# Second pass of the mixer: the place of the feed-forward down-projection and of the closing layer norm in the software pipeline

A Trainium2 kernel in raw Bass, reviewed for correctness before it was run.

## The reference

~~~python
import numpy as np
import jax
import jax.numpy as jnp
def _softmax(x, axis=-1):
    return jax.nn.softmax(x, axis=axis)
def _gelu(x):
    return jax.nn.gelu(x, approximate=True)
def _silu(x):
    return jax.nn.silu(x)
def _sigmoid(x):
    return jax.nn.sigmoid(x)
def _layernorm(x, axis=-1, eps=1e-05):
    m = jnp.mean(x, axis=axis, keepdims=True)
    v = jnp.var(x, axis=axis, keepdims=True)
    return (x - m) / jnp.sqrt(v + eps)
def _scatter_add(tgt, idx, src, axis=0):
    return tgt.at[idx].add(src)
def _segment_sum(src, seg, n):
    return jax.ops.segment_sum(src, seg, n)
kernel_name = 'mk_gps_d1_gnn_r8_1dfabd'
def setup_inputs(seed: int=0):
    np.random.seed(seed)
    _w = jnp.asarray
    def _rec_inputs():
        import jax
        import jax.numpy as jnp
        _gk = jax.random.key(seed)
        x = -0.0003713 + 1 * jax.random.normal(jax.random.fold_in(_gk, 1), (6250, 256), jnp.float32)
        _s = jax.random.randint(jax.random.fold_in(_gk, 2), (50000,), 0, 6250, jnp.int32)
        _d = jax.random.randint(jax.random.fold_in(_gk, 3), (50000,), 0, 6250, jnp.int32)
        _loop = jnp.arange(6250, dtype=jnp.int32)
        src = jnp.concatenate([_s, _d, _loop])
        dst = jnp.concatenate([_d, _s, _loop])
        _o = jnp.argsort(dst, stable=True)
        src = src[_o]
        dst = dst[_o]
        edge_attr_64 = -5.16925e-05 + 1.00005 * jax.random.normal(jax.random.fold_in(_gk, 12), (106250, 64), jnp.float32)
        return (x, src, dst, edge_attr_64)
    x, src, dst, edge_attr_64 = _rec_inputs()
    def _L0_gnn_setup():
        import jax, jax.numpy as jnp
        import numpy as np
        N = 6250
        E = 200000
        IN_F = 256
        EDGE_F = 64
        HALF = IN_F // 2
        BASE = IN_F + HALF
        OUT_F = 256
        NEG_SLOPE = 0.01
        key = jax.random.key(seed)
        ks = jax.random.split(key, 10)
        x = jax.random.normal(ks[0], (N, IN_F), dtype=jnp.float32)
        edge_index = jax.random.randint(ks[1], (2, E), 0, N, dtype=jnp.int64)
        edge_attr = jax.random.normal(ks[2], (E, EDGE_F), dtype=jnp.float32)
        batch = jnp.sort(jax.random.randint(ks[3], (N,), 0, 512, dtype=jnp.int64))
        W_edge = jax.random.normal(ks[4], (EDGE_F, HALF), dtype=jnp.float32) * 0.05
        b_edge = jnp.zeros((HALF,), dtype=jnp.float32)
        W_conv = jax.random.normal(ks[5], (BASE, OUT_F), dtype=jnp.float32) * 0.05
        b_conv = jnp.zeros((OUT_F,), dtype=jnp.float32)
        W_res = jax.random.normal(ks[6], (BASE, OUT_F), dtype=jnp.float32) * 0.05
        b_res = jnp.zeros((OUT_F,), dtype=jnp.float32)
        return {'x': x, 'edge_index': edge_index, 'edge_attr': edge_attr, 'batch': batch, 'W_edge': W_edge, 'b_edge': b_edge, 'W_conv': W_conv, 'b_conv': b_conv, 'W_res': W_res, 'b_res': b_res}
    _L0_gnn_all = _L0_gnn_setup()
    _L0_gnn_in = {k: v for k, v in _L0_gnn_all.items() if k in ('W_edge', 'b_edge', 'W_conv', 'b_conv', 'W_res', 'b_res')}
    del _L0_gnn_all
    def _L0_mix_setup():
        import jax, jax.numpy as jnp
        import numpy as np
        D_MODEL = 256
        NHEAD = 8
        D_HEAD = D_MODEL // NHEAD
        DIM_FF = 1024
        B, L = (4, 2048)
        LN_EPS = 1e-05
        def _layernorm(x, g, b):
            mu = jnp.mean(x, axis=-1, keepdims=True)
            var = jnp.mean((x - mu) ** 2, axis=-1, keepdims=True)
            return (x - mu) * jax.lax.rsqrt(var + LN_EPS) * g + b
        def _phi(x):
            return jnp.where(x > 0, x + 1.0, jnp.exp(x))
        key = jax.random.key(seed)
        ks = jax.random.split(key, 16)
        s_in = 1.0 / np.sqrt(D_MODEL)
        s_ff = 1.0 / np.sqrt(DIM_FF)
        inp = {'x': jax.random.normal(ks[0], (B, L, D_MODEL), dtype=jnp.float32), 'Wq': jax.random.normal(ks[1], (D_MODEL, D_MODEL), dtype=jnp.float32) * s_in, 'bq': jnp.zeros((D_MODEL,), jnp.float32), 'Wk': jax.random.normal(ks[2], (D_MODEL, D_MODEL), dtype=jnp.float32) * s_in, 'bk': jnp.zeros((D_MODEL,), jnp.float32), 'Wv': jax.random.normal(ks[3], (D_MODEL, D_MODEL), dtype=jnp.float32) * s_in, 'bv': jnp.zeros((D_MODEL,), jnp.float32), 'Wo': jax.random.normal(ks[4], (D_MODEL, D_MODEL), dtype=jnp.float32) * s_in, 'bo': jnp.zeros((D_MODEL,), jnp.float32), 'W1': jax.random.normal(ks[5], (D_MODEL, DIM_FF), dtype=jnp.float32) * s_in, 'b1': jnp.zeros((DIM_FF,), jnp.float32), 'W2': jax.random.normal(ks[6], (DIM_FF, D_MODEL), dtype=jnp.float32) * s_ff, 'b2': jnp.zeros((D_MODEL,), jnp.float32), 'ln1_g': jnp.ones((D_MODEL,), jnp.float32), 'ln1_b': jnp.zeros((D_MODEL,), jnp.float32), 'ln2_g': jnp.ones((D_MODEL,), jnp.float32), 'ln2_b': jnp.zeros((D_MODEL,), jnp.float32)}
        return inp
    _L0_mix_all = _L0_mix_setup()
    _L0_mix_in = {k: v for k, v in _L0_mix_all.items() if k in ('Wq', 'bq', 'Wk', 'bk', 'Wv', 'bv', 'Wo', 'bo', 'W1', 'b1', 'W2', 'b2', 'ln1_g', 'ln1_b', 'ln2_g', 'ln2_b')}
    del _L0_mix_all
    def _L0_ffn_setup():
        import jax, jax.numpy as jnp
        import numpy as np
        B, S, D, E, H, K = (4, 512, 256, 8, 512, 2)
        key = jax.random.key(seed)
        ks = jax.random.split(key, 6)
        x = jax.random.normal(ks[0], (B, S, D), jnp.float32)
        Wg = jax.random.normal(ks[1], (D, E), jnp.float32) * 0.02
        bg = jnp.zeros((E,), jnp.float32)
        W1 = jax.random.normal(ks[2], (E, D, H), jnp.float32) * 0.02
        b1 = jnp.zeros((E, H), jnp.float32)
        W2 = jax.random.normal(ks[3], (E, H, D), jnp.float32) * 0.02
        b2 = jnp.zeros((E, D), jnp.float32)
        return {'x': x, 'Wg': Wg, 'bg': bg, 'W1': W1, 'b1': b1, 'W2': W2, 'b2': b2}
    _L0_ffn_all = _L0_ffn_setup()
    _L0_ffn_in = {k: v for k, v in _L0_ffn_all.items() if k in ('Wg', 'bg', 'W1', 'b1', 'W2', 'b2')}
    del _L0_ffn_all
    return {'x': x, 'src': src, 'dst': dst, 'edge_attr_64': edge_attr_64, 'L0_gnn_W_edge': _L0_gnn_in['W_edge'], 'L0_gnn_b_edge': _L0_gnn_in['b_edge'], 'L0_gnn_W_conv': _L0_gnn_in['W_conv'], 'L0_gnn_b_conv': _L0_gnn_in['b_conv'], 'L0_gnn_W_res': _L0_gnn_in['W_res'], 'L0_gnn_b_res': _L0_gnn_in['b_res'], 'L0_mix_Wq': _L0_mix_in['Wq'], 'L0_mix_bq': _L0_mix_in['bq'], 'L0_mix_Wk': _L0_mix_in['Wk'], 'L0_mix_bk': _L0_mix_in['bk'], 'L0_mix_Wv': _L0_mix_in['Wv'], 'L0_mix_bv': _L0_mix_in['bv'], 'L0_mix_Wo': _L0_mix_in['Wo'], 'L0_mix_bo': _L0_mix_in['bo'], 'L0_mix_W1': _L0_mix_in['W1'], 'L0_mix_b1': _L0_mix_in['b1'], 'L0_mix_W2': _L0_mix_in['W2'], 'L0_mix_b2': _L0_mix_in['b2'], 'L0_mix_ln1_g': _L0_mix_in['ln1_g'], 'L0_mix_ln1_b': _L0_mix_in['ln1_b'], 'L0_mix_ln2_g': _L0_mix_in['ln2_g'], 'L0_mix_ln2_b': _L0_mix_in['ln2_b'], 'L0_ffn_Wg': _L0_ffn_in['Wg'], 'L0_ffn_bg': _L0_ffn_in['bg'], 'L0_ffn_W1': _L0_ffn_in['W1'], 'L0_ffn_b1': _L0_ffn_in['b1'], 'L0_ffn_W2': _L0_ffn_in['W2'], 'L0_ffn_b2': _L0_ffn_in['b2']}
def reference(x, src, dst, edge_attr_64, L0_gnn_W_edge, L0_gnn_b_edge, L0_gnn_W_conv, L0_gnn_b_conv, L0_gnn_W_res, L0_gnn_b_res, L0_mix_Wq, L0_mix_bq, L0_mix_Wk, L0_mix_bk, L0_mix_Wv, L0_mix_bv, L0_mix_Wo, L0_mix_bo, L0_mix_W1, L0_mix_b1, L0_mix_W2, L0_mix_b2, L0_mix_ln1_g, L0_mix_ln1_b, L0_mix_ln2_g, L0_mix_ln2_b, L0_ffn_Wg, L0_ffn_bg, L0_ffn_W1, L0_ffn_b1, L0_ffn_W2, L0_ffn_b2):
    import jax
    import jax.numpy as jnp
    def _L0_gnn_ref(x, edge_index, edge_attr, batch, W_edge, b_edge, W_conv, b_conv, W_res, b_res):
        import jax, jax.numpy as jnp
        import numpy as np
        N = 6250
        E = 200000
        IN_F = 256
        EDGE_F = 64
        HALF = IN_F // 2
        BASE = IN_F + HALF
        OUT_F = 256
        NEG_SLOPE = 0.01
        n = x.shape[0]
        src, dst = (edge_index[0], edge_index[1])
        per_node = jax.ops.segment_sum(edge_attr, src, num_segments=n)
        per_node = jax.nn.leaky_relu(per_node @ W_edge + b_edge, negative_slope=NEG_SLOPE)
        h = jnp.concatenate([x, per_node], axis=1)
        identity = h
        hw = h @ W_conv
        ones = jnp.ones((src.shape[0],), dtype=hw.dtype)
        deg = jax.ops.segment_sum(ones, dst, num_segments=n) + 1.0
        dinv = jax.lax.rsqrt(deg)
        norm = dinv[src] * dinv[dst]
        agg = jax.ops.segment_sum(norm[:, None] * hw[src], dst, num_segments=n)
        out = agg + (dinv * dinv)[:, None] * hw + b_conv
        out = out + identity @ W_res + b_res
        return jax.nn.relu(out)
    def _L0_mix_ref(x, Wq, bq, Wk, bk, Wv, bv, Wo, bo, W1, b1, W2, b2, ln1_g, ln1_b, ln2_g, ln2_b):
        import jax, jax.numpy as jnp
        import numpy as np
        D_MODEL = 256
        NHEAD = 8
        D_HEAD = D_MODEL // NHEAD
        DIM_FF = 1024
        B, L = (4, 2048)
        LN_EPS = 1e-05
        def _layernorm(x, g, b):
            mu = jnp.mean(x, axis=-1, keepdims=True)
            var = jnp.mean((x - mu) ** 2, axis=-1, keepdims=True)
            return (x - mu) * jax.lax.rsqrt(var + LN_EPS) * g + b
        def _phi(x):
            return jnp.where(x > 0, x + 1.0, jnp.exp(x))
        Bq, Lq, _ = x.shape
        q = (x @ Wq + bq).reshape(Bq, Lq, NHEAD, D_HEAD)
        k = (x @ Wk + bk).reshape(Bq, Lq, NHEAD, D_HEAD)
        v = (x @ Wv + bv).reshape(Bq, Lq, NHEAD, D_HEAD)
        q_phi = _phi(q)
        k_phi = _phi(k)
        kv = jnp.einsum('blhd,blhe->bhde', k_phi, v)
        k_sum = k_phi.sum(axis=1)
        z = 1.0 / (jnp.einsum('blhd,bhd->blh', q_phi, k_sum) + 1e-06)
        out = jnp.einsum('blhd,bhde,blh->blhe', q_phi, kv, z)
        out = out.reshape(Bq, Lq, D_MODEL) @ Wo + bo
        x = _layernorm(x + out, ln1_g, ln1_b)
        ff = jax.nn.relu(x @ W1 + b1) @ W2 + b2
        x = _layernorm(x + ff, ln2_g, ln2_b)
        return x
    def _L0_ffn_ref(x, Wg, bg, W1, b1, W2, b2):
        import jax, jax.numpy as jnp
        import numpy as np
        B, S, D, E, H, K = (4, 512, 256, 8, 512, 2)
        Bv, Sv, Dv = x.shape
        gate_scores = x @ Wg + bg
        _, idx = jax.lax.top_k(gate_scores, K)
        mask = jax.nn.one_hot(idx, E, dtype=x.dtype).sum(axis=-2)
        xf = x.reshape(-1, Dv)
        mf = mask.reshape(-1, E)
        h = jax.nn.gelu(jnp.einsum('td,edh->teh', xf, W1) + b1[None], approximate=False)
        y = jnp.einsum('teh,ehd->ted', h, W2) + b2[None]
        out = jnp.einsum('ted,te->td', y, mf)
        return out.reshape(Bv, Sv, Dv)
    edge_index = jnp.stack([src, dst])
    batch0 = jnp.zeros((6250,), jnp.int32)
    xn = _layernorm(x, axis=-1)
    x = x + _L0_gnn_ref(xn, edge_index, edge_attr_64, batch0, L0_gnn_W_edge, L0_gnn_b_edge, L0_gnn_W_conv, L0_gnn_b_conv, L0_gnn_W_res, L0_gnn_b_res) + _L0_mix_ref(xn[None], L0_mix_Wq, L0_mix_bq, L0_mix_Wk, L0_mix_bk, L0_mix_Wv, L0_mix_bv, L0_mix_Wo, L0_mix_bo, L0_mix_W1, L0_mix_b1, L0_mix_W2, L0_mix_b2, L0_mix_ln1_g, L0_mix_ln1_b, L0_mix_ln2_g, L0_mix_ln2_b)[0]
    x = x + _L0_ffn_ref(_layernorm(x, axis=-1)[None], L0_ffn_Wg, L0_ffn_bg, L0_ffn_W1, L0_ffn_b1, L0_ffn_W2, L0_ffn_b2)[0]
    return x
_drawn_inputs = setup_inputs
def setup_inputs(seed=0):
    import zlib
    import numpy as np
    out = dict(_drawn_inputs(seed))
    spreads = {'L0_gnn_b_edge': (0.0, 0.381),
     'L0_gnn_b_conv': (0.0, 0.1),
     'L0_gnn_b_res': (0.0, 0.1),
     'L0_mix_bq': (0.0, 0.8),
     'L0_mix_bk': (0.0, 0.8),
     'L0_mix_bv': (0.0, 0.1),
     'L0_mix_bo': (0.0, 0.1),
     'L0_mix_b1': (0.0, 0.1),
     'L0_mix_b2': (0.0, 0.1),
     'L0_mix_ln1_g': (1.0, 0.2),
     'L0_mix_ln1_b': (0.0, 0.1),
     'L0_mix_ln2_g': (1.0, 0.2),
     'L0_mix_ln2_b': (0.0, 0.1),
     'L0_ffn_bg': (0.0, 0.1),
     'L0_ffn_b1': (0.0, 0.476),
     'L0_ffn_b2': (0.0, 0.1)}
    factors = {'L0_mix_Wq': 8.0, 'L0_mix_Wk': 8.0, 'L0_mix_Wv': 6.224}
    for name, (base, spread) in spreads.items():
        noise = np.random.default_rng([zlib.crc32(name.encode()), seed]).standard_normal(out[name].shape)
        drawn = base * np.exp(spread * noise) if base else spread * noise
        out[name] = jnp.asarray(drawn.astype(out[name].dtype))
    for name, factor in factors.items():
        out[name] = (out[name] * factor).astype(out[name].dtype)
    return out
~~~

## The kernel before

This version passed the check below.

Parts that the change does not touch are left out, as marked.

~~~python
from contextlib import ExitStack
import concourse.bass as bass
from concourse import mybir
F32 = mybir.dt.float32
F32R = mybir.dt.float32r
BF16 = mybir.dt.bfloat16
I32 = mybir.dt.int32
U32 = mybir.dt.uint32
ALU = mybir.AluOpType
ACT = mybir.ActivationFunctionType
AX_X = mybir.AxisListType.X
P = 128
N = 6250
NT = -(-N // P)
NP = NT * P
LAST = N - (NT - 1) * P
E = 106250
CH = 16
NCH = -(-E // (P * CH))
ET = NCH * CH
EP = ET * P
D = 256
KD = D // P
EF = 64
FF = 1024
KF = FF // P
NEXP = 8
HID = 512
KH = HID // P
HEAD = 32
NTAB = 4
TROWS = NP + P
QUADS = ET // 4
RQ = 8
GRP = 4
NG = NT // GRP
NF = NG // 2
assert NG == 2 * NF
BG = 7
LN_EPS = 1e-5
LRELU = 0.01
INSERT = (5, 12, 19, 26)
LOADS = 26 * 16
TC = ET // 8
def wait(eng, sem, value):
    if isinstance(value, int) and value <= 0:
        return
    eng.wait_ge(sem, value)
def build(nc, A, out):
    with ExitStack() as ctx:
        def sb(name, shape, dt=F32):
            return ctx.enter_context(nc.sbuf_tensor(name, shape, dt))
        def bank(name, shape=(P, 512), dt=F32):
            return ctx.enter_context(nc.psum_tensor(name, list(shape), dt))
        def sem(name):
            return ctx.enter_context(nc.semaphore(name))
        early = ctx.enter_context(ExitStack())
        def sa(name, shape, dt=F32):
            return early.enter_context(nc.sbuf_tensor(name, shape, dt))
        def dram(name, shape, dt=F32):
            return nc.dram_tensor(name, shape, dt).ap()
# ... lines 62 to 105 left out
        w_1 = sa("w_1", [P, KD, FF])
        w_2 = sa("w_2", [P, KF, D])
        w_cr = sa("w_cr", [P, 3, 512])
        w_e = sa("w_e", [EF, P])
        bc = {n: sa("bc_" + n, [P, D]) for n in ("bk", "bv", "bo", "b2", "g1", "c1", "g2", "c2", "bc", "br")}
        bq_c = sa("bq_c", [P, KD])
        b1_c = sa("b1_c", [P, KF])
        be_c = sa("be_c", [P, 1])
        raw_i = sa("raw_i", [P, ET], I32)
# ... lines 115 to 163 left out
        y1T = sa("y1T", [P, KD, P])
        hT = sa("hT", [P, KF, P])
        mixo = sa("mixo", [P, D])
        part = sa("part", [P, BG, P])
# ... lines 168 to 190 left out
        maskT = acc[0:NEXP].rearrange("p n d -> p (n d)")[:, 0:512]
        ps0, ps1, ps2, ps3, ps4, ps5, ps6, ps7 = [bank(f"ps{i}") for i in range(8)]
        psT = [ps0, ps1]
        loaded, const_ready, idents, edges_in, edge_rows, edge_ps, edge_cols = (
# ... lines 195 to 200 left out
        scat = [sem(f"scat{r}") for r in range(NTAB)]
        oh_ready, deg_mm, deg_added = sem("oh_ready"), sem("deg_mm"), sem("deg_added")
        x_in, xn_ready, xT_ps, xT_ready, xn_out, xnT_out = (
            sem(n) for n in ("x_in", "xn_ready", "xT_ps", "xT_ready", "xn_out", "xnT_out"))
        kv_proj, kmin_ready, kexp_ready, phi_ready, kv_mm, kv_added, bd_ready = (
            sem(n) for n in ("kv_proj", "kmin_ready", "kexp_ready", "phi_ready", "kv_mm", "kv_added", "bd_ready"))
        xT2_in, xn2_in, x2_in, q_mm, qp_ready, qm_ready, qe_ready, qphi_ready = (
            sem(n) for n in ("xT2_in", "xn2_in", "x2_in", "q_mm", "qp_ready", "qm_ready", "qe_ready", "qphi_ready"))
        nd_mm, o_ready, o_mm, y1_ready, y1T_ps, y1T_ready, h_mm, relu_ready, z_mm, mix_ready, mix_out = (
            sem(n) for n in ("nd_mm", "o_ready", "o_mm", "y1_ready", "y1T_ps", "y1T_ready", "h_mm",
                             "relu_ready", "z_mm", "mix_ready", "mix_out"))
        dinv_ready, count_mm, tab_ready = sem("dinv_ready"), sem("count_mm"), sem("tab_ready")
        part_in, xTg_in, part_ready, pT_ps, pT_ready, e_mm, e_ready, eT_ready, c_mm, gb_ready, g_out_s, b_out_s = (
# ... lines 214 to 232 left out
        def _(sp):
# ... lines 234 to 244 left out
            load(w_1[:], A["L0_mix_W1"].rearrange("(k p) n -> p k n", p=P))
            load(w_2[:], A["L0_mix_W2"].rearrange("(k p) n -> p k n", p=P))
            load(w_cr[:, :, 0:D], A["L0_gnn_W_conv"].rearrange("(k p) n -> p k n", p=P))
            load(w_cr[:, :, D:], A["L0_gnn_W_res"].rearrange("(k p) n -> p k n", p=P))
# ... lines 249 to 265 left out
            def pass1_loads(i, tiles):
                wait(sp, xn_ready, i)
                sp.dma_start(xg[:, 0:tiles] if tiles > 1 else xg[:, 0, :],
                             rows(A["x"], i * GRP, tiles)).then_inc(x_in, 16)
            def attr_load(i, h):
                wait(sp, seg_summed, 4 * i - 4 + 2 * h + 2)
                sp.dma_start(attr[:, h], attr_pm[:, bass.ds(i * CH + 8 * h, 8), :]).then_inc(attr_in[h], 16)
            def pass2_loads(b, i=None):
                wait(sp, q_mm, b)
                sp.dma_start(xT2[:].rearrange("p k r -> p (k r)"), rows(xnT_d, b)).then_inc(xT2_in, 16)
                if i is not None:
                    attr_load(i, 0)
                wait(sp, y1_ready, b)
                sp.dma_start(xn2[:], rows(xn_d, b)).then_inc(xn2_in, 16)
                if i is not None:
                    attr_load(i, 1)
                wait(sp, mix_ready, b)
                sp.dma_start(x2[:], rows(A["x"], b)).then_inc(x2_in, 16)
            def first_loads(i):
# ... lines 285 to 288 left out
            for n_ in range(2 * NEXP):
                e = n_ // 2
                wait(sp, wlo_ready, n_ - 1)
                src = A["L0_ffn_W1"][e] if n_ % 2 == 0 else A["L0_ffn_W2"][e]
                sp.dma_start(wst[:, n_ % 2].rearrange("p (k n) -> p k n", k=KD if n_ % 2 == 0 else KH),
                             src.rearrange("(k p) n -> p k n", p=P)).then_inc(wst_in[n_ % 2], 16)
            with sp.Fori(1, NF) as i:
# ... lines 296 to 300 left out
            pass2_loads(1, NF + 1)
            with sp.Fori(NF + 2, NCH) as i:
                pass2_loads(i - NF, i)
            with sp.Fori(NCH - NF, NT) as b:
                pass2_loads(b)
            for s in scat:
# ... lines 307 to 325 left out
            def store(g, tiles):
                wait(sp, comb_done, NEXP * g + NEXP)
                sp.dma_start(rows(out, g * GRP, tiles), acc[:, 0:tiles] if tiles > 1 else acc[:, 0, :]).then_inc(stored, 16)
            tile_loads(0)
            for part_ in range(2):
# ... lines 331 to 343 left out
        def _(pool):
# ... lines 345 to 356 left out
            def alone(s, value):
                if isinstance(value, int):
                    return wait(pool, s, value)
                pool.wait_ge(s, value)
# ... lines 361 to 374 left out
            scatter_chunk(0)
            with pool.Fori(1, NCH) as i:
                scatter_chunk(i)
            pool.wait_ge(tab_ready, 1)
            pool.wait_ge(g_out_s, 16 * (NT // BG))
            pool.wait_ge(b_out_s, 16 * (NT // BG))
            def gather(i):
                for h in range(2):
# ... lines 383 to 386 left out
                    for k in range(RQ // 2 * h, RQ // 2 * (h + 1)):
                        q = RQ * i + k
                        if not isinstance(i, int):
                            alone(agg_half, pool.value_load(needtab[0:1, bass.ds(q, 1)], min_val=2, max_val=2 * (QUADS + NT) + 2))
                        for jj in range(4):
# ... lines 392 to 401 left out
        def _(pe):
            T = nc.tensor
            def mm(o, l, r, first, last):
                return T.matmul(o, l, r, start=first, stop=last)
            pe.wait_ge(loaded, LOADS)
            pe.wait_ge(idents, 8)
            for t in range(2):
                for c in range(8):
                    k = 8 * t + c
                    wait(pe, edge_cols, k - 1)
                    pe.wait_ge(edge_rows, k + 1)
                    T.transpose(psT[k % 2][:, 0:TC], edge_f[:, k % 2, :], ident[0:TC, 0:TC]).then_inc(edge_ps, 1)
            def src_rows(i, k):
                wait(pe, src_staged, i + 1)
                wait(pe, eq_ready, 4 * i + k - 1)
                for j in range(4):
                    ins = T.transpose(psT[k % 2][:, j * P:(j + 1) * P],
                                      src_st[:, 4 * k + j:4 * k + j + 1].to_broadcast([P, P]), ident[:])
                ins.then_inc(src_bc, 1)
            def seg_sum(i, k):
                if k % 2 == 0:
                    wait(pe, attr_in[k // 2], 16 * (i + 1))
                wait(pe, dup_ready, 4 * i + k + 1)
                wait(pe, sums_ready, 4 * i + k)
                for j in range(4):
                    mm(ps2[:, j * EF:(j + 1) * EF], eq[:, k % 2, j, :], attr[:, k // 2, 4 * (k % 2) + j, :], True, True)
                    ins = mm(ps2[:, 4 * EF + j:4 * EF + j + 1], dup[:, k % 2, j, :], one_bf[:], True, True)
                ins.then_inc(seg_summed, 1)
            def degrees(i):
                wait(pe, oh_ready, i + 1)
                wait(pe, deg_added, i)
                for t in range(CH):
                    ins = mm(ps5[:, 0:NT], oh_r[:, t, :], oh_b[:, t, :], t == 0, t == CH - 1)
                ins.then_inc(deg_mm, 1)
            def pass1(i, tiles, c=None, k=0):
                def turn(j):
                    wait(pe, xT_ready, GRP * i + j - 1)
                    for k in range(KD):
                        ins = T.transpose([ps6, ps7][j % 2][:, k * P:(k + 1) * P],
                                          xng[:, j, k * P:(k + 1) * P], ident[:])
                    ins.then_inc(xT_ps, 1)
                def project(j):
                    wait(pe, xT_ready, GRP * i + j + 1)
                    wait(pe, kmin_ready, GRP * i + j)
                    for k in range(KD):
                        ins = mm(ps3[:, 0:512], xT_st[:, j, k, :], w_kv[:, k, :], k == 0, k == KD - 1)
                    ins.then_inc(kv_proj, 1)
                def kv(j):
                    n = P if tiles > 1 else LAST
                    wait(pe, phi_ready, GRP * i + j + 1)
                    wait(pe, kv_added, GRP * i + j)
                    for c in range(KD):
                        ins = mm(ps4[:, c * (P + 1):(c + 1) * (P + 1)], kb[0:n, j % 2, c * P:(c + 1) * P],
                                 va[0:n, j % 2, c, :], True, True)
                    ins.then_inc(kv_mm, 1)
                if c is not None:
                    src_rows(c, k)
                    if k == 0:
                        degrees(c)
                wait(pe, xn_ready, i + 1)
                turn(0)
                for j in range(tiles):
                    if j + 1 < tiles:
                        turn(j + 1)
                    project(j)
                    if j:
                        kv(j - 1)
                    if c is not None and j == 0:
                        src_rows(c, k + 1)
                    if c is not None and j == 1:
                        seg_sum(c, k)
                kv(tiles - 1)
                if c is not None:
                    seg_sum(c, k + 1)
            def pass2(b, i=None):
                wait(pe, xT2_in, 16 * (b + 1))
                wait(pe, y1_ready, b)
                for m in range(KD):
                    for k in range(KD):
                        ins = mm(ps3[:, m * P:(m + 1) * P], w_q[:, k, m * P:(m + 1) * P], xT2[:, k, :], k == 0, k == KD - 1)
                ins.then_inc(q_mm, 1)
                if i is not None:
                    src_rows(i, 0)
                    src_rows(i, 1)
                wait(pe, qphi_ready, b + 1)
                for m in range(KD):
                    mm(ps4[:, m * P:(m + 1) * P], kv_bd[:, m, :], qp[:, m, :], True, True)
                    ins = mm(ps4[:, D + m * P:D + (m + 1) * P], ks_bd[:, m, :], qp[:, m, :], True, True)
                ins.then_inc(nd_mm, 1)
                if i is not None:
                    seg_sum(i, 0)
                    src_rows(i, 2)
                wait(pe, o_ready, b + 1)
                for k in range(KD):
                    ins = mm(ps3[:, D:2 * D], on[:, k, :], w_o[:, k, :], k == 0, k == KD - 1)
                ins.then_inc(o_mm, 1)
                if i is not None:
                    seg_sum(i, 1)
                    src_rows(i, 3)
                wait(pe, y1_ready, b + 1)
                for k in range(KD):
                    ins = T.transpose(ps4[:, k * P:(k + 1) * P], y1[:, k * P:(k + 1) * P], ident[:])
                ins.then_inc(y1T_ps, 1)
                wait(pe, y1T_ready, b + 1)
                for m in range(KF):
                    for k in range(KD):
                        ins = mm([ps6, ps7][m // 4][:, (m % 4) * P:(m % 4 + 1) * P], w_1[:, k, m * P:(m + 1) * P],
                                 y1T[:, k, :], k == 0, k == KD - 1)
                    if m % 4 == 3:
                        ins.then_inc(h_mm, 1)
                if i is not None:
                    seg_sum(i, 2)
                    seg_sum(i, 3)
                wait(pe, mix_ready, b)
                if i is not None:
                    degrees(i)
                    wait(pe, deg_added, i + 1)
                for m in range(KF):
                    if m % 4 == 0:
                        wait(pe, relu_ready, 2 * b + m // 4 + 1)
                    ins = mm(ps5[:, D:2 * D], hT[:, m, :], w_2[:, m, :], m == 0, m == KF - 1)
                ins.then_inc(z_mm, 1)
            def first_step(i):
                for h in range(2):
                    pass1(2 * i + h, GRP, i, 2 * h)
            first_step(0)
            with pe.Fori(1, NF) as i:
                first_step(i)
            pass1(NG, 1)
            pe.wait_ge(bd_ready, 1)
            pass2(0, NF)
            pass2(1, NF + 1)
            with pe.Fori(NF + 2, NCH) as i:
                pass2(i - NF, i)
            with pe.Fori(NCH - NF, NT) as b:
                pass2(b)
            pe.wait_ge(deg_added, NCH)
            pe.wait_ge(mix_ready, NT)
            mm(ps5[:, 0:NT], ones[:], deg[:], True, True).then_inc(count_mm, 1)
            def gcn(i):
                def turn(j):
                    wait(pe, pT_ready, BG * i + j)
                    T.transpose(ps5[:, 0:P], part[:, j, :], ident[:]).then_inc(pT_ps, 1)
                wait(pe, part_ready, i + 1)
                wait(pe, xTg_in, 16 * (i + 1))
                for j in range(BG):
                    t = BG * i + j
                    turn(j)
                    wait(pe, gb_ready, t)
                    for k in range(KD):
                        mm(ps6[:], xT_g[:, j, k, :], w_cr[:, k, :], k == 0, False)
                    wait(pe, pT_ready, t + 1)
                    mm(ps4[:, 0:P], w_e[:], partT[0:EF, :], True, True).then_inc(e_mm, 1)
                    wait(pe, eT_ready, t + 1)
                    mm(ps6[:], eT[:], w_cr[:, KD, :], False, True).then_inc(c_mm, 1)
            pe.wait_ge(tab_ready, 1)
            gcn(0)
            with pe.Fori(1, NT // BG) as i:
                gcn(i)
            pe.sem_inc(agg_half, 2)
            def aggregate(b):
                lo = pe.value_load(qtab[0:1, bass.ds(b, 1)], min_val=0, max_val=QUADS - 1)
                hi = pe.value_load(qtab[0:1, bass.ds(b + 1, 1)], min_val=0, max_val=QUADS - 1)
                wait(pe, agg_read, b)
                mm(ps0[:, 0:D], zero_bf[:, 0:P], zero_bf[:, 0:D], True, False)
                with pe.Fori(lo, hi + 1) as q:
                    for h in range(2):
                        pe.wait_ge(oneh_ready, (q + b) * 2 + h + 1)
                        for jj in (2 * h, 2 * h + 1):
                            pe.wait_ge(gat[jj], q * 16 + 16)
                            ins = mm(ps0[:, 0:D], oh[:, jj, :], ring[:, bass.ds((q % RQ) * (4 * D) + jj * D, D)], False, False)
                        ins.then_inc(agg_half, 1)
                mm(ps0[:, 0:D], zero_bf[:, 0:P], zero_bf[:, 0:D], False, True).then_inc(agg_done, 1)
            THREE = ((0, 0), (1, 0), (0, 1))
            def experts(g, tiles, following):
                W = tiles * P
                wait(pe, xl_ready, GRP * g + tiles)
                wait(pe, comb_done, NEXP * g)
                for k in range(KD):
                    for r in range(tiles):
                        ins = T.transpose([ps2, ps3][k][:, r * P:(r + 1) * P], xl4[:, r, k * P:(k + 1) * P], ident[:])
                ins.then_inc(xlT_ps, 1)
                wait(pe, xlThi_ready, g + 1)
                wait(pe, xlTlo_ready, g + 1)
                wait(pe, maskT_ready, g)
                def up(u):
                    e, m = u // KH, u % KH
                    wait(pe, gelu_ready, NEXP * KH * g + max(u - 1, 0))
                    n = 0
                    for k in range(KD):
                        for a, b in THREE:
                            ins = mm([ps6, ps7][u % 2][:, 0:W], f_1[a][:, e, k * HID + m * P:k * HID + (m + 1) * P],
                                     xlT[b][:, k, 0:W], n == 0, n == 5)
                            n += 1
                    ins.then_inc(up_mm, 1)
                def down(u):
                    e, m = u // KH, u % KH
                    wait(pe, gelu_ready, NEXP * KH * g + u + 1)
                    wait(pe, lo_ready, NEXP * KH * g + u + 1)
                    if m == 0:
                        wait(pe, comb_done, NEXP * g + max(e - 1, 0))
                        if e == 1:
                            wait(pe, acc_ready, g + 1)
                    for r in range(tiles):
                        y = [[ps2, ps3], [ps4, ps5]][e % 2][r // 2][:, (r % 2) * D:(r % 2 + 1) * D]
                        for n, (a, b) in enumerate(THREE):
                            ins = T.matmul(y, hhl[a][:, u % 2, r * P:(r + 1) * P], f_2[b][:, e, m * D:(m + 1) * D],
# ... lines 609 to 613 left out
                for r in range(tiles):
                    n = 0
                    for k in range(KD):
                        for a, b in THREE:
                            ins = mm(ps1[:, r * NEXP:(r + 1) * NEXP], xlT[a][:, k, r * P:(r + 1) * P],
                                     [wg_hi, wg_lo][b][:, k, :], n == 0, n == 5)
                            n += 1
                ins.then_inc(gate_mm, 1)
                for u in range(NEXP * KH):
                    down(u)
                    if u + 2 < NEXP * KH:
                        up(u + 2)
# ... lines 626 to 630 left out
                    if u == 2:
                        wait(pe, maskT_ready, g + 1)
                        for r in range(tiles):
                            ins = mm([ps4, ps5][r // 2][:, (r % 2) * D:(r % 2 + 1) * D], maskT[:, r * P:(r + 1) * P], fb2[:], True, True)
                        ins.then_inc(bias_mm, 1)
                    if u in INSERT and INSERT.index(u) < following:
# ... lines 637 to 647 left out
        def _(act):
            S = nc.scalar
# ... lines 650 to 661 left out
            def pass1(i, tiles, c=None, q=0):
# ... lines 663 to 668 left out
                for j in range(tiles):
# ... lines 670 to 672 left out
                    S.activation(ke[:, j % 2, :], ke[:, j % 2, :], ACT.Exp).then_inc(kexp_ready, 1)
                    if c is not None and j == 1:
                        quad(c, q)
                if c is not None:
                    quad(c, q + 1)
                wait(act, xT_ready, GRP * i + tiles)
                act.dma_start(rows(xn_d, i * GRP, tiles), xng[:, 0:tiles] if tiles > 1 else xng[:, 0, :]).then_inc(xn_out, 16)
                act.dma_start(rows(xnT_d, i * GRP, tiles),
                              xT_st[:].rearrange("p n k r -> p n (k r)") if tiles > 1
                              else xT_st[:, 0].rearrange("p k r -> p (k r)")).then_inc(xnT_out, 16)
            def store(b):
                wait(act, mix_ready, b + 1)
                act.dma_start(rows(mix_d, b), mixo[:]).then_inc(mix_out, 16)
            def pass2(b, i=None):
# ... lines 687 to 690 left out
                S.activation(qm[:], qm[:], ACT.Exp).then_inc(qe_ready, 1)
                if i is not None:
                    quad(i, 0)
                    quad(i, 1)
                if not isinstance(b, int) or b:
                    store(b - 1)
                wait(act, y1T_ps, b + 1)
                S.copy(y1T[:].rearrange("p k r -> p (k r)"), ps4[:, 0:D]).then_inc(y1T_ready, 1)
                for m in range(KF):
                    if m % 4 == 0:
                        wait(act, h_mm, 2 * b + m // 4 + 1)
                    ins = S.activation(hT[:, m, :], [ps6, ps7][m // 4][:, (m % 4) * P:(m % 4 + 1) * P], ACT.Relu,
                                       bias=b1_c[:, m:m + 1])
                    if m % 4 == 3:
                        ins.then_inc(relu_ready, 1)
                        if i is not None:
                            quad(i, 2 + m // 4)
            def first_step(i):
# ... lines 709 to 723 left out
            pass2(1, NF + 1)
            with act.Fori(NF + 2, NCH) as i:
                pass2(i - NF, i)
            with act.Fori(NCH - NF, NT) as b:
                pass2(b)
            store(NT - 1)
            def gcn(i):
                for j in range(BG):
                    t = BG * i + j
                    wait(act, pT_ps, t + 1)
                    S.copy(partT[:], ps5[:, 0:P]).then_inc(pT_ready, 1)
                    wait(act, e_mm, t + 1)
                    S.activation(e1[:], ps4[:, 0:P], ACT.Identity, bias=be_c[:, 0:1]).then_inc(e_ready, 1)
# ... lines 737 to 744 left out
            def experts(g, tiles):
                W = tiles * P
# ... lines 747 to 767 left out
        def _(dve):
            V = nc.vector
            def rsqrt(result, v, n, eps):
# ... lines 771 to 779 left out
                for step in range(3):
                    if n == 1:
                        V.tensor_scalar(t, y, y, a, ALU.mult, ALU.mult)
                    else:
                        V.tensor_tensor(t, y, y, ALU.mult)
                        dve.drain()
                        V.tensor_tensor(t, t, a, ALU.mult)
                    dve.drain()
                    V.scalar_tensor_tensor(out=result if step == 2 else y, in0=t, scalar=1.5, in1=y,
                                           op0=ALU.add, op1=ALU.mult)
                    dve.drain()
# ... lines 791 to 825 left out
            for t in range(2):
                for c in range(8):
# ... lines 828 to 832 left out
                    if t == 0:
                        V.tensor_copy(dst_t[:, cols], psT[k % 2][:, 0:TC]).then_inc(edge_cols, 1)
                    else:
                        V.tensor_scalar(src_t[:, cols], psT[k % 2][:, 0:TC], float(NP - 1), None,
                                        ALU.min).then_inc(edge_cols, 1)
# ... lines 838 to 858 left out
            def degrees(i):
                wait(dve, deg_mm, i + 1)
                V.tensor_tensor(deg[:], deg[:], ps5[:, 0:NT], ALU.add).then_inc(deg_added, 1)
            def quad(i, k):
                wait(dve, src_bc, 4 * i + k + 1)
                wait(dve, seg_summed, 4 * i + k - 1)
                V.tensor_tensor(eq[:, k % 2], psT[k % 2][:].rearrange("p (j e) -> p j e", j=4),
                                src_st[:, 4 * k:4 * k + 4].unsqueeze(2).to_broadcast([P, 4, P]),
                                ALU.is_equal).then_inc(eq_ready, 1)
                dve.drain()
                V.tensor_tensor(dup[:, k % 2], eq[:, k % 2], before[:].unsqueeze(1).to_broadcast([P, 4, P]),
                                ALU.mult).then_inc(dup_ready, 1)
            def index(i, h):
                s = slice(8 * h, 8 * h + 8)
                V.tensor_scalar(shift[:, h], src_st[:, s], -1.0, trash[:, 0:1], ALU.mult, ALU.add)
                wait(dve, sums_ready, 4 * i + 2 * h + 2)
                V.tensor_scalar(again[:, h], cnt[:, s], 1.0, None, ALU.min)
                dve.drain()
                V.tensor_tensor(shift[:, h], shift[:, h], again[:, h], ALU.mult)
                dve.drain()
                for q in scat:
                    wait(dve, q, 16 * (4 * i - 4 + 2 * h + 2))
                V.tensor_tensor(idx_st[:, s], src_st[:, s], shift[:, h], ALU.add).then_inc(idx_ready, 1)
            def pass1(i, tiles, c=None, q=0):
                wait(dve, x_in, 16 * (i + 1))
                for j in range(tiles):
                    V.bn_stats(stats[:, j, :], xg[:, j, :])
                dve.drain()
                for j in range(tiles):
                    V.bn_aggr(mv[:, j, :], stats[:, j, :])
                dve.drain()
                rsqrt(rs[:, 3, 0:tiles], mv[:, 0:tiles, 1], tiles, LN_EPS)
                wait(dve, xn_out, 16 * i)
                for j in range(tiles):
                    ins = V.tensor_scalar(xng[:, j, :], xg[:, j, :], mv[:, j, 0:1], rs[:, 3, j:j + 1], ALU.subtract, ALU.mult)
                ins.then_inc(xn_ready, 1)
                def front(j):
                    wait(dve, kv_proj, GRP * i + j + 1)
                    wait(dve, kv_mm, GRP * i + j - 1)
                    V.tensor_tensor(kb[:, j % 2], ps3[:, 0:D], bc["bk"][:], ALU.add)
                    V.tensor_tensor(va[:, j % 2, :, 0:P], ps3[:, D:].rearrange("p (c e) -> p c e", c=KD),
                                    bc["bv"][:].rearrange("p (c e) -> p c e", c=KD), ALU.add)
                    dve.drain()
                    V.tensor_scalar(ke[:, j % 2], kb[:, j % 2], 0.0, None, ALU.min).then_inc(kmin_ready, 1)
                def back(j):
                    wait(dve, kexp_ready, GRP * i + j + 1)
                    V.scalar_tensor_tensor(out=kb[:, j % 2], in0=kb[:, j % 2], scalar=0.0, in1=ke[:, j % 2],
                                           op0=ALU.max, op1=ALU.add).then_inc(phi_ready, 1)
                def add(j):
                    wait(dve, kv_mm, GRP * i + j + 1)
                    V.tensor_tensor(kv_acc[:], kv_acc[:], ps4[:, 0:KD * (P + 1)].rearrange("p (c e) -> p c e", c=KD),
                                    ALU.add).then_inc(kv_added, 1)
                front(0)
                for j in range(tiles):
                    if c is not None and j < 2:
                        quad(c, q + j)
                    back(j)
                    if j + 1 < tiles:
                        front(j + 1)
                    add(j)
                    dve.drain()
                if c is not None:
                    index(c, q // 2)
            def pass2(b, i=None):
                if i is not None:
                    head(i)
                wait(dve, q_mm, b + 1)
                for m in range(KD):
                    ins = V.tensor_scalar(qm[:, m, :], ps3[:, m * P:(m + 1) * P], bq_c[:, m:m + 1], 0.0, ALU.add, ALU.min)
                ins.then_inc(qm_ready, 1)
                if i is not None:
                    quad(i, 0)
                wait(dve, qe_ready, b + 1)
                wait(dve, qp_ready, b + 1)
                V.tensor_tensor(qp[:], qp[:], qm[:], ALU.add).then_inc(qphi_ready, 1)
                if i is not None:
                    quad(i, 1)
                if not isinstance(b, int) or b:
                    finish(b - 1)
                wait(dve, nd_mm, b + 1)
                den = qm[:].rearrange("p k r -> p (k r)")
                V.tensor_scalar(den, ps4[:, D:2 * D], 1e-6, None, ALU.add)
                dve.drain()
                V.reciprocal(den, den)
                wait(dve, xn2_in, 16 * (b + 1))
                V.tensor_tensor(xn2[:], xn2[:], bc["bo"][:], ALU.add)
                dve.drain()
                V.tensor_tensor(on[:].rearrange("p k r -> p (k r)"), ps4[:, 0:D], den, ALU.mult).then_inc(o_ready, 1)
                wait(dve, o_mm, b + 1)
                V.tensor_tensor(zt[:], ps3[:, D:2 * D], xn2[:], ALU.add)
                dve.drain()
                normalise(zt[:], zt[:])
                dve.drain()
                V.tensor_tensor(zt[:], zt[:], bc["g1"][:], ALU.mult)
                dve.drain()
                V.tensor_tensor(y1[:], zt[:], bc["c1"][:], ALU.add).then_inc(y1_ready, 1)
                dve.drain()
                V.tensor_tensor(zt[:], y1[:], bc["b2"][:], ALU.add)
                if i is not None:
                    quad(i, 2)
                    quad(i, 3)
                    index(i, 0)
                    onehot_dst(i)
                    index(i, 1)
                    degrees(i)
                dve.drain()
            def finish(b):
                wait(dve, z_mm, b + 1)
                V.tensor_tensor(zt[:], ps5[:, D:2 * D], zt[:], ALU.add)
                wait(dve, x2_in, 16 * (b + 1))
                V.tensor_tensor(x2[:], x2[:], bc["c2"][:], ALU.add)
                dve.drain()
                normalise(zt[:], zt[:])
                dve.drain()
                V.tensor_tensor(zt[:], zt[:], bc["g2"][:], ALU.mult)
                dve.drain()
                wait(dve, mix_out, 16 * b)
                V.tensor_tensor(mixo[:], zt[:], x2[:], ALU.add).then_inc(mix_ready, 1)
            def first_step(i):
                head(i)
                onehot_dst(i)
                for h in range(2):
                    pass1(2 * i + h, GRP, i, 2 * h)
                degrees(i)
            first_step(0)
            for n_ in range(2 * NEXP):
                dve.wait_ge(whi_ready, n_ + 1)
                wait(dve, f_out[n_ % 2], 32 * (n_ // 2))
                V.tensor_tensor(wlo[:, n_ % 2], wst[:, n_ % 2], whi[:, n_ % 2].bitcast(F32), ALU.subtract).then_inc(wlo_ready, 1)
            with dve.Fori(1, NF) as i:
                first_step(i)
            pass1(NG, 1)
            for c in range(KD):
                V.tensor_tensor(kv_bd[:, c, :], kv_acc[:, c, 0:P], headmask[:], ALU.mult)
                ins = V.tensor_scalar(ks_bd[:, c, :], headmask[:], kv_acc[:, c, P:P + 1], None, ALU.mult)
            ins.then_inc(bd_ready, 1)
            pass2(0, NF)
            pass2(1, NF + 1)
            with dve.Fori(NF + 2, NCH) as i:
                pass2(i - NF, i)
            with dve.Fori(NCH - NF, NT) as b:
                pass2(b)
            finish(NT - 1)
            dve.drain()
            rsqrt(dinv[:], deg[:], NT, 1.0)
            dve.wait_ge(count_mm, 1)
            V.tensor_copy(cum_f[:], ps5[:, 0:NT])
            dve.drain()
            V.tensor_tensor_scan(cum[:], ones[:, 0:NT], cum_f[:], 0.0, ALU.mult, ALU.add)
            dve.drain()
            V.tensor_scalar(cum_i[:], cum[:], 1.0, -1.0, ALU.max, ALU.add)
            dve.drain()
            V.tensor_single_scalar(cum_i[:], cum_i[:], 9, op=ALU.arith_shift_right)
            dve.drain()
            V.tensor_copy(qtab[:, 1:NT + 1], cum_i[0:1, :])
            V.tensor_copy(qlast[:], cum_i[0:1, :])
            dve.drain()
            step = QUADS // 16
            wide = oh_r[0:1].rearrange("p t e -> p (t e)").bitcast(F32)[:, 0:step * NT].rearrange("p (q b) -> p q b", b=NT)
# ... lines 1018 to 1116 left out
            def experts(g, tiles, following):
                W = tiles * P
# ... lines 1119 to 1122 left out
                for u in range(NEXP * KH):
# ... lines 1124 to 1130 left out
                    if u == 3:
                        wait(dve, stored, 16 * g)
                        wait(dve, bias_mm, g + 1)
                        for r in range(0, tiles, 2):
                            n = min(2, tiles - r)
                            ins = V.tensor_tensor(acc[:, r:r + n], x_in4[:, r:r + n],
                                                  [ps4, ps5][r // 2][:, 0:n * D].rearrange("p (n d) -> p n d", n=n), ALU.add)
                        ins.then_inc(acc_ready, 1)
                    if u % KH == 0 and u or u == NEXP * KH - 1:
                        for e in [u // KH - 1] if u < NEXP * KH - 1 else [NEXP - 1]:
                            dve.drain()
                            wait(dve, dn_mm, NEXP * KH * g + KH * (e + 1))
                            for r in range(tiles):
                                ins = V.scalar_tensor_tensor(
                                    out=acc[:, r, :], in0=[[ps2, ps3], [ps4, ps5]][e % 2][r // 2][:, (r % 2) * D:(r % 2 + 1) * D],
                                    scalar=mask[:, r, e:e + 1], in1=acc[:, r, :], op0=ALU.mult, op1=ALU.add)
                            ins.then_inc(comb_done, 1)
# ... lines 1148 to 1163 left out
_INS = ["x", "src", "dst", "edge_attr_64", "L0_gnn_W_edge", "L0_gnn_b_edge", "L0_gnn_W_conv", "L0_gnn_b_conv",
# ... lines 1165 to 1167 left out
def kernel(**inputs):
# ... lines 1169 to 1176 left out
    for name in _INS:
# ... lines 1178 to 1185 left out
        aps[name] = nc.dram_tensor(f"in_{name}", a.shape, mybir.dt.from_np(a.dtype), kind="ExternalInput").ap()
    out = nc.dram_tensor("out", (NP, D), F32, kind="ExternalOutput").ap()
# ... lines 1188 to 1191 left out
~~~

## The change

The second FFN matmul of node tile b moves out of the tail of `pass2(b)` on the tensor engine into a helper, `down`. It is issued one tile later, right after the attention numerator and denominator matmuls of tile b+1. The vector engine's `finish(b - 1)` moves behind `o_ready` to match. The tensor engine then no longer stalls on the ReLU at the end of each tile, and the attention output projection can run while the vector engine closes the previous tile.

~~~diff
--- before.py
+++ after.py
@@ -472,8 +472,16 @@
                         seg_sum(c, k)
                 kv(tiles - 1)
                 if c is not None:
                     seg_sum(c, k + 1)
+            def down(b, i):
+                wait(pe, mix_ready, b)
+                wait(pe, deg_added, i + 1)
+                for m in range(KF):
+                    if m % 4 == 0:
+                        wait(pe, relu_ready, 2 * b + m // 4 + 1)
+                    ins = mm(ps5[:, D:2 * D], hT[:, m, :], w_2[:, m, :], m == 0, m == KF - 1)
+                ins.then_inc(z_mm, 1)
             def pass2(b, i=None):
                 wait(pe, xT2_in, 16 * (b + 1))
                 wait(pe, y1_ready, b)
                 for m in range(KD):
@@ -487,8 +495,10 @@
                 for m in range(KD):
                     mm(ps4[:, m * P:(m + 1) * P], kv_bd[:, m, :], qp[:, m, :], True, True)
                     ins = mm(ps4[:, D + m * P:D + (m + 1) * P], ks_bd[:, m, :], qp[:, m, :], True, True)
                 ins.then_inc(nd_mm, 1)
+                if not isinstance(b, int) or b:
+                    down(b - 1, i - 1 if i is not None else NCH - 1)
                 if i is not None:
                     seg_sum(i, 0)
                     src_rows(i, 2)
                 wait(pe, o_ready, b + 1)
@@ -511,17 +521,10 @@
                         ins.then_inc(h_mm, 1)
                 if i is not None:
                     seg_sum(i, 2)
                     seg_sum(i, 3)
-                wait(pe, mix_ready, b)
                 if i is not None:
                     degrees(i)
-                    wait(pe, deg_added, i + 1)
-                for m in range(KF):
-                    if m % 4 == 0:
-                        wait(pe, relu_ready, 2 * b + m // 4 + 1)
-                    ins = mm(ps5[:, D:2 * D], hT[:, m, :], w_2[:, m, :], m == 0, m == KF - 1)
-                ins.then_inc(z_mm, 1)
             def first_step(i):
                 for h in range(2):
                     pass1(2 * i + h, GRP, i, 2 * h)
             first_step(0)
@@ -534,8 +537,9 @@
             with pe.Fori(NF + 2, NCH) as i:
                 pass2(i - NF, i)
             with pe.Fori(NCH - NF, NT) as b:
                 pass2(b)
+            down(NT - 1, NCH - 1)
             pe.wait_ge(deg_added, NCH)
             pe.wait_ge(mix_ready, NT)
             mm(ps5[:, 0:NT], ones[:], deg[:], True, True).then_inc(count_mm, 1)
             def gcn(i):
@@ -932,10 +936,8 @@
                 wait(dve, qp_ready, b + 1)
                 V.tensor_tensor(qp[:], qp[:], qm[:], ALU.add).then_inc(qphi_ready, 1)
                 if i is not None:
                     quad(i, 1)
-                if not isinstance(b, int) or b:
-                    finish(b - 1)
                 wait(dve, nd_mm, b + 1)
                 den = qm[:].rearrange("p k r -> p (k r)")
                 V.tensor_scalar(den, ps4[:, D:2 * D], 1e-6, None, ALU.add)
                 dve.drain()
@@ -943,8 +945,10 @@
                 wait(dve, xn2_in, 16 * (b + 1))
                 V.tensor_tensor(xn2[:], xn2[:], bc["bo"][:], ALU.add)
                 dve.drain()
                 V.tensor_tensor(on[:].rearrange("p k r -> p (k r)"), ps4[:, 0:D], den, ALU.mult).then_inc(o_ready, 1)
+                if not isinstance(b, int) or b:
+                    finish(b - 1)
                 wait(dve, o_mm, b + 1)
                 V.tensor_tensor(zt[:], ps3[:, D:2 * D], xn2[:], ALU.add)
                 dve.drain()
                 normalise(zt[:], zt[:])
~~~

## The check

The check is the build for the chip, then a run in the instruction-level simulator with its race detector on. The run must end, and the outputs must be finite and agree with the reference within bounds. The ways it can end:

A. it passes
B. a data race: two accesses to the same memory (SBUF, PSUM or DRAM) that nothing orders, a PSUM bank conflict among them
C. a semaphore race: a wait that different increments can meet, or an increment or clear that is not ordered with a wait and can change what the wait sees
D. deadlock or hang: instructions wait on each other for ever, whether the build finds the cycle, the simulator stops, or the run times out
E. NaN or inf turns up in an output or on the way
F. wrong values: finite, but they differ from the reference by more than the check allows
G. a read of memory that was never written or still holds another tile's data, or an access out of bounds
H. the build refuses the kernel: no space, an operand or instruction that the hardware rules do not allow, or a check of the builder such as low-precision accumulation
I. the chip stops the program with an error

## The review, before the run

**ps5, shared by degree counts (columns 0:49) and z (columns 256:512).** This is the riskiest resource, because `wait(pe, mix_ready, b)` no longer stands before `degrees(i)`.
- In `pass2(b)`, `down(b-1)` fills z and `finish(b-1)` reads it.
- PE then passes `wait(pe, y1_ready, b + 1)` before it reaches `degrees(i)`. On DVE, `y1_ready` of tile b is raised after `finish(b-1)`, with drains between. The degree write therefore cannot meet the z read in the bank.
- `down(b-1, i-1)` waits for `mix_ready >= b-1`, so `finish(b-2)` has read the old z.
- It also waits for `deg_added >= i`, so DVE has read `degrees(i-1)`.
- Each group's start clears only written-bits, and the other group is complete and read by then.

**Chunk numbers.** Tile b carries chunk i = b + NF.
- `pass2(1, NF+1)` calls `down(0, NF)`, and the loop calls `down(i-NF-1, i-1)`.
- The first trip without a chunk is b = NCH-NF, which calls `down(b-1, NCH-1)`. That matches the last chunk.
- `down(NT-1, NCH-1)` after the loops supplies the last z. `z_mm` totals NT, which `finish(NT-1)` needs.

**hT, a single buffer.** ACT rewrites it for tile b only after `h_mm >= 2b+1`. PE raises `h_mm` after `down(b-1)` in its in-order stream. The reads wait for `relu_ready` at 2(b-1)+1 and 2(b-1)+2.

**ps6/ps7.** `down(b-1)` waits for both ReLU halves of tile b-1 before PE writes h of tile b. The final `down` does the same before `gcn` uses ps6.

**zt.** It holds `y1 + b2` of tile b-1 across the trip. `finish(b-1)` still runs before `zt = ps3 + xn2` of tile b, and the drain ending `pass2` covers its first read.

**qm as `den`.** `finish` and its drains no longer stand between `qp += qm` and the overwrite of qm. On tail trips without `quad`, the path `qphi_ready` → PE → `nd_mm` → DVE orders the two.

**x2 and mixo.** SP loads x2 for tile b after `mix_ready >= b`. `finish(b-1)` waits for `x2_in >= 16b` and `mix_out >= 16(b-1)`. Both counts are met by earlier trips.

**Deadlock.**
- `finish(b-1)` needs `z_mm >= b`. PE issues that after `nd_mm`, before it waits on `o_ready`.
- `o_ready` needs `nd_mm` and `xn2_in`. SP loads xn2 before it blocks on `mix_ready >= b` for x2.
- ACT stops in `store(b-1)` until `finish(b-1)`. Its `quad(i,0)` and `quad(i,1)` come earlier and need `seg_sum(i,0)` and `seg_sum(i,1)`, which wait on `o_ready` at most.
- DVE raises `o_ready` before `finish`, so no cycle closes. For the next trip, xT2 needs `mix_ready` only at b.

**Least trusted place.** `finish` ends with `mixo = zt + x2`, and the next vector instruction is now `zt = ps3 + xn2`, with only `wait(dve, o_mm, b + 1)` between. `o_mm` does not depend on that `mixo` add's increment of `mix_ready`. Before the change, drains lay between that read and that write.

This is a write after a read on one in-order engine. The VectorE page of the Trainium skill warns of stale read-after-write, where a result is still in the pipeline. Here the earlier instruction streams its inputs in before the later one streams its outputs out. Over the same 256 columns the values are safe, and a detector would have to be stricter than the pipeline to object. All read-after-write pairs near the move keep their drains.

**Names and numerics.** `down(u)` inside `experts` is a local that shadows the new helper only there. The register arithmetic has the form `finish(b - 1)` already used. The arithmetic and the accumulation order are unchanged.

Chances: A 79%, B 11%, C 2%, D 4%, E 0.5%, F 1.5%, G 0.5%, H 1%, I 0.5%.

Forecast: A.

## The result

The version failed with a data race.

~~~text
RaceCondition: Single-core race (core 0)
WRITE(zt) without proper synchronization with prior op READ(zt) which is DVE instruction #829, but this WRITE is only synchronized with DVE instructions through #828.
Prior Instruction I-7919 : DVE TensorTensor out=[dt.float32@mixo_set:[[256, 128], [1, 256]]] in=[dt.float32@zt_set:[[256, 128], [1, 256]], dt.float32@x2_set:[[256, 128], [1, 256]]] op=AluOpType.add  update:S[mix_ready]++1
Current Instruction I-7921 : DVE TensorTensor wait:S[o_mm]>=2 out=[dt.float32@zt_set:[[256, 128], [1, 256]]] in=[dt.float32@ps3_set+256:[[512, 128], [1, 256]], dt.float32@xn2_set:[[256, 128], [1, 256]]] op=AluOpType.add 
~~~

## The repair

A later version passed the same check. Against the failing version:

~~~diff
--- before.py
+++ after.py
@@ -942,18 +942,19 @@
                 V.tensor_scalar(den, ps4[:, D:2 * D], 1e-6, None, ALU.add)
                 dve.drain()
                 V.reciprocal(den, den)
                 wait(dve, xn2_in, 16 * (b + 1))
                 V.tensor_tensor(xn2[:], xn2[:], bc["bo"][:], ALU.add)
                 dve.drain()
                 V.tensor_tensor(on[:].rearrange("p k r -> p (k r)"), ps4[:, 0:D], den, ALU.mult).then_inc(o_ready, 1)
                 if not isinstance(b, int) or b:
                     finish(b - 1)
+                    dve.drain()
                 wait(dve, o_mm, b + 1)
                 V.tensor_tensor(zt[:], ps3[:, D:2 * D], xn2[:], ALU.add)
                 dve.drain()
                 normalise(zt[:], zt[:])
                 dve.drain()
                 V.tensor_tensor(zt[:], zt[:], bc["g1"][:], ALU.mult)
                 dve.drain()
                 V.tensor_tensor(y1[:], zt[:], bc["c1"][:], ALU.add).then_inc(y1_ready, 1)
                 dve.drain()
~~~

## Why

The change moved `finish(b - 1)` from before the `nd_mm` wait to just after the instruction that raises `o_ready`. The last vector instruction of `finish` is `V.tensor_tensor(mixo[:], zt[:], x2[:], ALU.add).then_inc(mix_ready, 1)`, which reads `zt`. In program order the next lines in `pass2` are `wait(dve, o_mm, b + 1)` and `V.tensor_tensor(zt[:], ps3[:, D:2 * D], xn2[:], ALU.add)`, which overwrites `zt`. No drain stands between the read and the write.

These two instructions are the ones in the message. The prior one writes `mixo`, reads `zt` and `x2`, and updates `mix_ready`. The current one waits for `o_mm` at 2 and writes `zt` from `ps3` and `xn2`. Since `pass2(b)` waits for `b + 1`, the value 2 belongs to `pass2(1, NF + 1)`. That is the first trip that calls `finish`, because `pass2(0, NF)` skips it, so the fault shows at the first opportunity.

The read is DVE instruction #829, and the write is ordered only behind DVE instructions through #828. That fits the code: the last `dve.drain()` in `finish` stands before the `mixo` add, so it covers what precedes the add and not the add itself.

The wait on `o_mm` does not help. PE raises `o_mm` after `wait(pe, o_ready, b + 1)`, and DVE raised `o_ready` before it entered `finish(b - 1)`. PE's new `down(b - 1, ...)` in the same trip waits for `mix_ready` at only b - 1, which the `mixo` add of `finish(b - 1)` does not supply. The other waits that PE passes before `o_mm` (loads, ReLU, degree counts, quads and vector work issued before `finish(b - 1)`) do not need that add either. Nothing on the way to `o_mm` follows that add.

Before the change, the same read and write existed, but two drains lay between them: one after `V.tensor_scalar(den, ...)` and one after the `xn2` add. They were written for `den` and `xn2` hazards by position, and they also ordered the `zt` pair. Moving `finish` past them removed that order.

The repair adds one line, `dve.drain()`, directly after `finish(b - 1)` and inside the same condition. It stands between the read and the overwrite on every trip that calls `finish`. Trip 0 has no such read and needs none. The line establishes the order that the detector asked for; it does not hide the access or change any value. The repaired version passed the check.

The repair touches nothing else. The new `down` helper, its place on PE, the chunk number passed to it, the shared bank `ps5`, the `hT` buffer and the later place of `finish` all stayed. But for the later place of `finish`, they are not part of the reported fault, and the passing run covers all of them as far as this check goes.

A wait by DVE on `mix_ready` at b before the write to `zt` should also order the pair; this was not run. The evidence does not settle whether the two instructions can overlap harmfully in time. The message reports missing synchronisation, not a wrong value.

## On a chip

Harm on a chip is not shown. The VectorE page of the Trainium skill measures stale results for a same-engine read after a write with no semaphore, but this is a write after a read, which it does not measure. Both instructions are in-order fp32 `tensor_tensor` adds over the same 256 columns, so it is likely that only the checker objects; that is an inference.

## The review in hindsight

The review found the exact pair, called it the least trusted place, and noted that drains had lain there before the change and that `o_mm` does not depend on that `mixo` add's increment of `mix_ready`. It still forecast a pass, with 11% on B.

The step that went wrong is taking "a detector would have to be stricter than the pipeline to object" as ground for a pass. It assumed, without support, that the detector takes program order on one engine as order for a write after a read. The argument about streaming concerns values on the engine, while the check has a race detector that asks for a synchronisation point.

The review was also uneven. For the overwrite of `qm` by `den` it sought a path and found `qphi_ready` → PE → `nd_mm` → DVE. For `zt` it found no path and closed the suspicion anyway.

The code shows the gap before any run: the last `dve.drain()` in `finish` precedes the `mixo` add, and only a wait on `o_mm` separates that add from the write to `zt`. Its closings for `ps5`, `hT`, the chunk numbers and deadlock agree with the repaired run.

## What to carry to other kernels

When a block of vector instructions moves, list the drains it used to have before the next overwrite of each buffer it reads, and check that one drain or semaphore path is still there. In this check the write after a read on the same engine seen here needed such a point; program order alone was reported as a race. A semaphore wait counts only if its increment comes causally after the end of the read in question: here `o_mm` could be met without the `mixo` add.
